# A change to a kernel

A Trainium2 kernel in Tile for eight cores. Each change is traced through the code before it is run; then its result is given, and at the end why.

## The inputs

From the reference program:

~~~python
kernel_name = 'mk_conv_preact_d2_conv_nchw512_r2_0f2770'
~~~

The reference program's inputs, by name, type and shape, before any split over the cores:

~~~text
x: bfloat16 [2, 256, 32, 32]
L0_conv_norm_w: bfloat16 [256]
L0_conv_norm_b: bfloat16 [256]
L0_conv_in_proj_w: bfloat16 [1024, 256]
L0_conv_conv_w: bfloat16 [512, 1, 4]
L0_conv_conv_b: bfloat16 [512]
L0_conv_x_proj_w: bfloat16 [48, 512]
L0_conv_dt_proj_w: bfloat16 [512, 16]
L0_conv_dt_proj_b: bfloat16 [512]
L0_conv_A_log: bfloat16 [512, 16]
L0_conv_D: bfloat16 [512]
L0_conv_out_proj_w: bfloat16 [256, 512]
L1_conv_qkv_w: bfloat16 [768, 256]
L1_conv_dw_w: bfloat16 [768, 1, 5, 5]
L1_conv_pw_w: bfloat16 [96, 8, 8]
L1_conv_proj_w: bfloat16 [256, 512]
L1_conv_bn_gamma: bfloat16 [256]
L1_conv_bn_beta: bfloat16 [256]
L1_conv_bn_mean: bfloat16 [256]
L1_conv_bn_var: bfloat16 [256]
~~~

## The kernel

This version passes the check below.

~~~python
import numpy as np
import ml_dtypes
import concourse.bass as bass
from concourse import mybir
from concourse.libnrt import PhysicalAddress, logical_to_physical_core_id
from concourse.replica_groups import get_dma_mask_from_physical
F32 = mybir.dt.float32
BF16 = mybir.dt.bfloat16
ACT = mybir.ActivationFunctionType
ALU = mybir.AluOpType
GROUP = ("core_b", "hbm")
TOKENS = 1024
FRONT = 512
SCAN = [(0, 512), (512, 384), (896, 128)]
BLOCKS = 16
SKEW = 6
DECAY = 2
POOL_PAIRS = [{1, 3}, {0, 2, 4}, {0, 1, 2, 3, 4}]
ENGINES = {mybir.EngineType.PE, mybir.EngineType.DVE, mybir.EngineType.Activation, mybir.EngineType.Pool}
def input_shard_spec():
    return {
        "x": ("core_a", None, None, None),
        "L0_conv_conv_w": (GROUP, None, None),
        "L0_conv_conv_b": (GROUP,),
        "L0_conv_x_proj_w": (None, GROUP),
        "L0_conv_dt_proj_w": (GROUP, None),
        "L0_conv_dt_proj_b": (GROUP,),
        "L0_conv_A_log": (GROUP, None),
        "L0_conv_D": (GROUP,),
        "L1_conv_qkv_w": (GROUP, None),
        "L1_conv_dw_w": (GROUP, None, None, None),
        "L1_conv_pw_w": (GROUP, None, None),
    }
def _tables():
    p = np.arange(128)
    ident = np.eye(128)
    gather = (np.arange(248)[None, :] == p[:, None] // 16 + 120).astype(np.float64)
    bd8 = (p[:, None] // 8 == p[None, :] // 8).astype(np.float64)
    hm = (p[:, None] // 8 == np.arange(16)[None, :]).astype(np.float64)
    center = np.concatenate([ident - 1 / 256, np.full((128, 128), -1 / 256)], axis=1)
    fold = (p[:, None] % 64 == np.arange(64)[None, :]).astype(np.float64)
    early = np.concatenate([ident, center, gather, bd8, hm, fold], axis=1).astype(ml_dtypes.bfloat16)
    k = np.arange(96)
    head, part, chan = k // 24, (k % 24) // 8, k % 8
    q = np.arange(128)
    late = []
    for m in range(2):
        for c in range(2):
            want = np.where(q < 64, *[(1, 2), (2, 0)][m])
            match = (4 * c + head[:, None] == (q[None, :] % 64) // 8) & (part[:, None] == want[None, :])
            late += [match, match & (chan[:, None] == q[None, :] % 8)]
    place = (head[:, None] == np.arange(32)[None, :] // 8) & (chan[:, None] == np.arange(32)[None, :] % 8)
    late = np.concatenate(late + [place], axis=1).astype(ml_dtypes.bfloat16)
    gm = (bd8 / 8192).astype(np.float32)
    rep = np.zeros((8, 128, 128))
    for core in range(8):
        mine = (p // 64 == core // 4)[:, None]
        rep[core] = mine * (p[:, None] % 16 == p[None, :] % 16)
    return early, late, gm, rep.astype(ml_dtypes.bfloat16)
def kernel(tc, ins, outs):
    nc = tc.nc
    early_np, late_np, gm_np, rep_np = _tables()
    tabs = {k: nc.inline_tensor(v, name=k + "_tab") for k, v in [("early", early_np), ("late", late_np), ("gm", gm_np), ("rep", rep_np)]}
    with (
        tc.sbuf_pool(name="per", bufs=1) as per,
        tc.sbuf_pool(name="work", bufs=2) as work,
        tc.psum_pool(name="ps", bufs=2) as psum,
    ):
        dtr = [per.tile([128, FRONT], F32, name=f"dtr{k}") for k in range(2)]
        bcr = [per.tile([128, 2 * FRONT], BF16, name=f"bcr{k}") for k in range(2)]
        last = len(SCAN) - 1
        yr = [per.tile([128, 8, n if k == last else n // 8], BF16, name=f"yr{k}") for k, (_, n) in enumerate(SCAN)]
        xs = [per.tile([128, 8, 2, n // 8], BF16, name=f"xs{k}") for k, (_, n) in enumerate(SCAN[:last])]
        x2g = [per.tile([128, 8, 2, 2, n // 8], BF16, name=f"x2g{k}") for k, (_, n) in enumerate(SCAN[:last])]
        stg = [per.tile([128, 8, 8], F32, name=f"stg{k}") for k in range(last)]
        x2r = per.tile([128, 8, 2, 128], BF16, name="x2r")
        attr = per.tile([128, 8, 128], BF16, name="attr")
        finr = per.tile([128, 2, 2, TOKENS], BF16, name="finr")
        landing = dict(dtr=dtr, bcr=bcr, yr=yr, xs=xs, x2g=x2g, stg=stg, x2r=x2r, attr=attr, finr=finr)
        received = [t[:] for t in dtr + bcr + yr + xs + x2g + stg + [x2r, attr, finr]]
        with tc.collective(replica_groups=[list(range(8))], shared_outs=received, sems=3 * len(SCAN) + 6) as cc:
            sems = list(cc.sems)
            def exchange(*pairs, **pattern):
                sem = sems.pop()
                inc = sum(cc.remote_dma_broadcast_einops(dst, src, remote_sem=sem, **pattern) for dst, src in pairs)
                cc.wait_inc(sem, inc, acquire=[dst for dst, _ in pairs])
            def collect(pieces):
                slots = [sems.pop() for _ in pieces]
                for arm in tc.SwitchCoreId([mybir.EngineType.Pool]):
                    first = arm.logical - arm.logical % 8
                    phys = [logical_to_physical_core_id(first + r, arm.node_id_4) for r in range(8)]
                    masks = [get_dma_mask_from_physical(p, phys[0]) for p in phys]
                    root = PhysicalAddress.from_phys(phys[0], node_id=arm.node_id_4)
                    me = arm.logical % 8
                    for (src, land), sem in zip(pieces, slots):
                        cc.remote_dma(land[:, 128 * me : 128 * me + 128], src, remote_sem=sem, pid=root.pnc, routing_id=root.rid, dma_engine_mask=masks[me])
                    if me == 0:
                        for (_, land), sem in zip(pieces, slots):
                            cc.wait_inc(sem, sum(m.bit_count() for m in masks), acquire=[land])
            with tc.manual_schedule(engines=ENGINES):
                _body(tc, nc, ins, outs[0], tabs, per, work, psum, exchange, collect, **landing)
def _body(tc, nc, ins, out, tabs, per, work, psum, exchange, collect, dtr, bcr, yr, xs, x2g, stg, x2r, attr, finr):
    V, S, G, T = nc.vector, nc.scalar, nc.gpsimd, nc.tensor
    def bank(tag, dtype=F32):
        width = 512 if dtype == F32 else 1024
        return psum.tile([128, width], dtype, name="b" + tag, tag=tag, bufs=1 if tag in "yz" else 2)
    xall = per.tile([128, 2, TOKENS], BF16, name="xall")
    xt = [xall[:, c, :] for c in range(2)]
    xsrc = ins["x"][0].rearrange("c h w -> c (h w)")
    nc.sync.dma_start(out=xt[0], in_=xsrc[0:128, :])
    S.dma_start(out=xt[1], in_=xsrc[128:256, :])
    early = per.tile([128, tabs["early"].shape[1]], BF16, name="early")
    nc.sync.dma_start(out=early[:], in_=tabs["early"][:, :])
    cuts = np.cumsum([0, 128, 256, 248, 128, 16, 64])
    ident, center, gath, bd8, hm, fold = [early[:, a:b] for a, b in zip(cuts[:-1], cuts[1:])]
    rows_a = per.tile([7, 128], BF16, name="rows_a")
    for k, name in enumerate(["norm_w", "norm_b"]):
        G.dma_start(out=rows_a[2 * k : 2 * k + 2, :], in_=ins["L0_conv_" + name][:].rearrange("(c p) -> c p", p=128))
    for k, name in enumerate(["conv_b", "dt_proj_b", "D"]):
        G.dma_start(out=rows_a[4 + k : 5 + k, :], in_=ins["L0_conv_" + name][:].unsqueeze(0))
    cw = per.tile([128, 4], BF16, name="cw")
    G.dma_start(out=cw[:], in_=ins["L0_conv_conv_w"][:, 0, :])
    gm = per.tile([128, 128], F32, name="gm")
    nc.sync.dma_start(out=gm[:], in_=tabs["gm"][:, :])
    pid = nc.sync.partition_id()
    wi = per.tile([128, 2, 256], BF16, name="wi")
    wi_src = ins["L0_conv_in_proj_w"][:, :].rearrange("(s q p) c -> q p s c", s=2, q=4)
    nc.sync.dma_start(out=wi[:], in_=wi_src[bass.ds(pid % 4, 1)].rearrange("a p s c -> (a p) s c"))
    wx = per.tile([48, 128], BF16, name="wx")
    nc.sync.dma_start(out=wx[:], in_=ins["L0_conv_x_proj_w"][:, :])
    rep = per.tile([128, 128], BF16, name="rep")
    nc.sync.dma_start(out=rep[:], in_=tabs["rep"][bass.ds(pid, 1), :, :].rearrange("a p c -> (a p) c"))
    wdt = per.tile([128, 16], BF16, name="wdt")
    nc.sync.dma_start(out=wdt[:], in_=ins["L0_conv_dt_proj_w"][:, :])
    alog = per.tile([16, 128], BF16, name="alog")
    nc.sync.dma_start(out=alog[:], in_=ins["L0_conv_A_log"][:, :].rearrange("(k d) n -> k (d n)", k=16))
    wo = per.tile([128, 2, 512], BF16, name="wo")
    nc.sync.dma_start(out=wo[:], in_=ins["L0_conv_out_proj_w"][:, :].rearrange("(c p) d -> p c d", p=128))
    late = per.tile([96, tabs["late"].shape[1]], BF16, name="late")
    nc.sync.dma_start(out=late[:], in_=tabs["late"][:, :])
    dwn = per.tile([96, 2, 25], BF16, name="dwn")
    pwn = per.tile([96, 2, 8], BF16, name="pwn")
    nc.sync.dma_start(out=dwn[:], in_=ins["L1_conv_dw_w"][:, 0, :, :].rearrange("(c p) a b -> p c (a b)", c=2))
    nc.sync.dma_start(out=pwn[:], in_=ins["L1_conv_pw_w"][:, :, :].rearrange("(c g) o i -> (g o) c i", c=2))
    wq = per.tile([96, 2, 256], BF16, name="wq")
    nc.sync.dma_start(out=wq[:], in_=ins["L1_conv_qkv_w"][:, :].rearrange("(c p) d -> p c d", p=96))
    rows_b = per.tile([8, 128], BF16, name="rows_b")
    for k, name in enumerate(["gamma", "beta", "mean", "var"]):
        nc.sync.dma_start(out=rows_b[2 * k : 2 * k + 2, :], in_=ins["L1_conv_bn_" + name][:].rearrange("(c p) -> c p", p=128))
    wp = per.tile([128, 2, 4, 2, 64], BF16, name="wp")
    for c in range(2):
        for g in range(2):
            nc.sync.dma_start(
                out=wp[:, c, :, 1 - g, :],
                in_=ins["L1_conv_proj_w"][128 * c : 128 * c + 128, 256 * g : 256 * g + 256].rearrange("p (j i) -> p j i", j=4))
    eps = per.tile([128, 1], F32, name="eps")
    V.memset(eps[:], 1e-5)
    tiny = per.tile([128, 1], F32, name="tiny")
    V.memset(tiny[:], 1e-15)
    half = per.tile([128, 8], F32, name="half")
    V.memset(half[:], -0.5)
    preload = per.tile([128, 1], F32, name="preload")
    euler = per.tile([128, 16], F32, name="euler")
    V.memset(euler[:], float(np.e))
    ones = per.tile([128, 1], BF16, name="ones")
    V.memset(ones[:], 1.0 / 256.0)
    blank = per.tile([128, 512], BF16, name="blank")
    V.memset(blank[:], 0.0)
    xin = per.tile([128, TOKENS + 4], BF16, name="xin")
    V.memset(xin[:, 0:4], 0.0)
    V.memset(finr[:, :, 0, :].bitcast(F32), 0.0)
    warm = per.tile([128, 2], F32, name="warm")
    S.activation(warm[:, 0:1], eps[:], ACT.Abs_reciprocal_sqrt, bias=eps[:])
    grp, grp_v, grp_s, grp_g = [e.snap(e.partition_id() // 4) for e in [T, V, S, G]]
    def heat(n, tag="z", width=512):
        t = bank(tag)
        for _ in range(n):
            T.matmul(t[:, 0:width], blank[:, 0:128], blank[:, 0:width], start=True, stop=True)
    def put(t, views):
        col = 0
        for v in views:
            rows, width = v.shape[0], v.free_size()
            T.transpose(t[0:width, col : col + rows], v, ident[0:rows, 0:rows])
            col += rows
    def inverse_std(dst, var, table):
        m = var.shape[0]
        if table:
            S.activation(dst, var, ACT.Abs_reciprocal_sqrt, bias=eps[0:m, :])
        else:
            V.tensor_scalar(var, var, 0.0, 1e-5, ALU.max, ALU.add)
            G.tensor_tensor(dst, var, half[0:m, 0 : var.free_size()], ALU.pow)
    def group_sum(g, stats, first, final):
        T.matmul(g[:, 0:4], gm[:], stats, start=first, stop=final)
    def group_scale(g, name):
        var = per.tile([128, 2], F32, name=name + "v")
        mean = per.tile([128, 2], F32, name=name + "m")
        V.tensor_copy(mean[:], g[:, 0:2])
        V.tensor_tensor(var[:], g[:, 0:2], mean[:], ALU.mult)
        V.tensor_tensor(var[:], g[:, 2:4], var[:], ALU.subtract)
        scale = per.tile([128, 2], F32, name=name + "s")
        inverse_std(scale[:], var[:], True)
        shift = per.tile([128, 2], F32, name=name + "t")
        return mean, scale, shift
    def group_shift(mean, scale, shift):
        V.scalar_tensor_tensor(shift[:], mean[:], -1.0, scale[:], ALU.mult, ALU.mult)
    def token_stats(src, sq, n):
        nb = n // 128
        st = bank("g")
        for w, pair in enumerate([src, sq]):
            for b in range(nb):
                for c in range(2):
                    T.matmul(st[:, nb * w + b : nb * w + b + 1], pair[c][:, 128 * b : 128 * b + 128], ones[:], start=(c == 0), stop=(c == 1))
        return st
    def token_scale(st, n, table, dst):
        m, nb = min(n, 128), max(n // 128, 1)
        var = work.tile([128, 4], F32, name="lnv")
        v = var[0:m, 0:nb]
        V.tensor_copy(v, st[0:m, 0:nb])
        yield
        V.tensor_tensor(v, v, v, ALU.mult)
        yield
        V.tensor_tensor(v, st[0:m, nb : 2 * nb], v, ALU.subtract)
        inverse_std(dst, v, table)
    def run(*steps):
        live = list(steps)
        while live:
            live = [g for g in live if next(g, live) is not live]
    def spread(cols, n):
        bc = bank("g")
        for b in range(n // 128):
            T.matmul(bc[:, 128 * b : 128 * b + 128], cols[:, b : b + 1].to_broadcast([128, 128]), ident, start=True, stop=True)
        return bc
    def centered(src, mats, n, tags):
        res = [bank(tag) for tag in tags]
        for o in range(2):
            for c in range(2):
                T.matmul(res[o][:, 0:n], mats(o, c), src[c], start=(c == 0), stop=(c == 1))
        return res
    img = [per.tile([128, 36, 36], BF16, name=f"img{m}") for m in range(2)]
    vT = per.tile([128, 8, 130], BF16, name="vT")
    taps = [per.tile([128, 25, 32], BF16, name=f"taps{m}") for m in range(2)]
    bnf = per.tile([128, 4, 2], F32, name="bnf")
    small = {}
    for m in range(2):
        G.memset(img[m][:], 0.0)
    G.memset(vT[:, :, 128:130], 1.0)
    G.memset(finr[:, :, 1, :].bitcast(F32), 0.0)
    heat(7)
    xg = [per.tile([128, TOKENS], BF16, name=f"xg{c}") for c in range(2)]
    xc = per.tile([128, TOKENS], BF16, name="xc")
    sz = per.tile([128, TOKENS], BF16, name="sz")
    st1 = per.tile([128, 5], F32, name="st1")
    for c in range(2):
        V.tensor_scalar(xg[c][:], xt[c], 1.0, 0.0, ALU.mult, ALU.add, accum_out=st1[:, c : c + 1])
        part = slice(0, TOKENS if c == 0 else TOKENS // 2)
        S.activation((xc if c == 0 else sz)[:, part], xt[c][:, part], ACT.Square, accum_out=st1[:, 2 + c : 3 + c])
    half_x = xt[1][:, TOKENS // 2 :]
    V.scalar_tensor_tensor(xin[:, 4 + TOKENS // 2 :], half_x, 1.0, half_x, ALU.mult, ALU.mult, accum_out=st1[:, 4:5])
    g = bank("g")
    group_sum(g, st1[:, 0:4], True, False)
    T.matmul(g[:, 3:4], gm[:], st1[:, 4:5], start=False, stop=True)
    m1, s1, _ = group_scale(g, "g1")
    heat(3)
    t = bank("y", BF16)
    put(t, [rows_a[:]])
    vec = per.tile([128, 7], F32, name="vec")
    vecb = per.tile([128, 7], BF16, name="vecb")
    S.copy(vecb[:], t[:, 0:7])
    S.copy(vec[:], t[:, 0:7])
    tw = bank("dt")
    for c in range(2):
        T.matmul(tw[:, 128 * c : 128 * c + 128], vecb[:, c : c + 1].to_broadcast([128, 128]), ident, start=True, stop=True)
    wrow = per.tile([128, 2, 128], BF16, name="wrow")
    S.copy(wrow[:].rearrange("p a b -> p (a b)"), tw[:, 0:256])
    cmat = per.tile([128, 2, 2, 128], BF16, name="cmat")
    for o in range(2):
        for c in range(2):
            G.tensor_tensor(cmat[:, o, c, :], wrow[:, o, :], center[:, 0:128] if o == c else center[:, 128:256], ALU.mult)
    bounds = per.tile([128, 2, 2], F32, name="bounds")
    G.tensor_scalar(bounds[:, 0, :], vec[:, 2:4], -1.0, -10.0, ALU.mult, ALU.add)
    G.tensor_scalar(bounds[:, 1, :], vec[:, 2:4], -1.0, 10.0, ALU.mult, ALU.add)
    wiT = per.tile([128, 4, 128], BF16, name="wiT")
    t = bank("y", BF16)
    put(t, [wi[:, s, 128 * c : 128 * c + 128] for s in range(2) for c in range(2)])
    S.copy(wiT[:].rearrange("p a b -> p (a b)"), t[:, 0:512])
    cdiag = per.tile([128, 5, 128], BF16, name="cdiag")
    cwf = per.tile([128, 4], F32, name="cwf")
    G.tensor_copy(cwf[:], cw[:])
    for k in range(4):
        G.tensor_scalar(cdiag[:, k, :], ident, cwf[:, k : k + 1], None, ALU.mult)
    bin_ = per.tile([128, 2], F32, name="bin")
    wxT = per.tile([128, 48], BF16, name="wxT")
    dtp = [per.tile([16, FRONT], F32, name=f"dtp{k}") for k in range(2)]
    bcp = [per.tile([16, 2, FRONT], BF16, name=f"bcp{k}") for k in range(2)]
    fr = [slice(FRONT * k, FRONT * k + FRONT) for k in range(2)]
    sq, pu, pz, st, bc, xl = {}, {}, {}, {}, {}, {}
    def apply_group(k):
        for c in range(2):
            V.tensor_scalar(xg[c][:, fr[k]], xt[c][:, fr[k]], m1[:, c : c + 1], s1[:, c : c + 1], ALU.subtract, ALU.mult)
        for c in range(2):
            V.tensor_scalar(xg[c][:, fr[k]], xg[c][:, fr[k]], 10.0, -10.0, ALU.min, ALU.max)
    def square(k):
        sq[k] = [work.tile([128, FRONT], BF16, name="sq", bufs=4) for _ in range(2)]
        for c in range(2):
            S.activation(sq[k][c][:], xg[c][:, fr[k]], ACT.Square)
    def stats(k):
        st[k] = token_stats([xg[c][:, fr[k]] for c in range(2)], [q[:] for q in sq[k]], FRONT)
    def normalize(k):
        xl[k] = []
        for o in range(2):
            v = work.tile([128, FRONT], BF16, name=f"xl{o}")
            xl[k].append(v)
            V.tensor_tensor(v[:], pu[k][o][:], rrow[k][:], ALU.mult)
            yield
            V.tensor_scalar(v[:], v[:], bounds[:, 0, o : o + 1], bounds[:, 1, o : o + 1], ALU.max, ALU.min)
            yield
    rrow = {}
    def row(k):
        bc = spread(invb[k], FRONT)
        rrow[k] = work.tile([128, FRONT], BF16, name="rrow")
        S.copy(rrow[k][:], bc[:])
    def in_proj(k, s):
        for c in range(2):
            T.matmul(pz[k][s][:], wiT[:, 2 * s + c, :], xl[k][c][:], start=(c == 0), stop=(c == 1))
    def causal_conv(k, tag):
        pc = bank(tag)
        for j in range(4):
            T.matmul(pc[:], cdiag[:, j, :], xin[:, 1 + fr[k].start + j : 1 + fr[k].stop + j], start=(j == 0), stop=(j == 3))
        return pc
    def x_proj(k):
        pd = [bank(tag) for tag in "yzg"]
        for w in range(3):
            T.matmul(pd[w][0:16, :], wxT[:, 16 * w : 16 * w + 16], xc[:, fr[k]], start=True, stop=True)
        return pd
    def send_front(k):
        exchange((dtr[k][:], dtp[k][:]), (bcr[k][:], bcp[k][:].rearrange("p a f -> p (a f)")), repeat="R p f -> S (R p) f")
    invb = [per.tile([128, 4], BF16, name=f"invb{k}") for k in range(2)]
    apply_group(0)
    square(0)
    apply_group(1)
    heat(3)
    stats(0)
    pu[0] = centered([xg[c][:, fr[0]] for c in range(2)], lambda o, c: cmat[:, o, c, :], FRONT, ["dx", "dx"])
    run(token_scale(st[0], FRONT, True, invb[0][:]))
    sq[1] = [work.tile([128, FRONT], BF16, name="sq", bufs=4) for _ in range(2)]
    for c in range(2):
        V.tensor_tensor(sq[1][c][:], xg[c][:, fr[1]], xg[c][:, fr[1]], ALU.mult)
    row(0)
    t = bank("y")
    for s in range(2):
        for c in range(2):
            T.matmul(t[:, s : s + 1], wiT[:, 2 * s + c, :], vecb[:, 2 + c : 3 + c], start=(c == 0), stop=(c == 1))
    V.tensor_copy(bin_[:], t[:, 0:2])
    t = bank("y", BF16)
    put(t, [wx[:]])
    V.tensor_copy(wxT[:], t[:, 0:48])
    stats(1)
    pu[1] = centered([xg[c][:, fr[1]] for c in range(2)], lambda o, c: cmat[:, o, c, :], FRONT, ["dt", "dt"])
    S.activation(warm[:, 1:2], rrow[0][:, 0:1], ACT.Silu)
    run(normalize(0), token_scale(st[1], FRONT, False, invb[1][:]))
    sel = per.tile([128, 128, 16], BF16, name="sel")
    G.tensor_copy(sel[:], ident.unsqueeze(2).to_broadcast([128, 128, 16]))
    wdr = per.tile([128, 8, 16], BF16, name="wdr")
    G.tensor_copy(wdr[:], wdt[:].unsqueeze(1).to_broadcast([128, 8, 16]))
    G.tensor_scalar(cdiag[:, 4, :], ident, vec[:, 6:7], None, ALU.mult)
    masked = [per.tile([96, 2, 16, 8], BF16, name=f"pwm{m}") for m in range(2)]
    tap_lhs = [[late[:, 256 * (2 * m + c) : 256 * (2 * m + c) + 256] for c in range(2)] for m in range(2)]
    for m in range(2):
        for c in range(2):
            G.tensor_tensor(masked[m][:, c], pwn[:, c].unsqueeze(1).to_broadcast([96, 16, 8]), tap_lhs[m][c][:, 0:128].rearrange("p (a b) -> p a b", b=8), ALU.mult)
    heat(2)
    pz[0] = [bank("dx") for _ in range(2)]
    in_proj(0, 0)
    V.tensor_scalar(xin[:, 4 : 4 + FRONT], pz[0][0][:], bin_[:, 0:1], None, ALU.add)
    in_proj(0, 1)
    row(1)
    pc = causal_conv(0, "y")
    S.activation(xc[:, fr[0]], pc[:], ACT.Silu, bias=vec[:, 4:5])
    run(normalize(1))
    pz[1] = [bank("dt") for _ in range(2)]
    pd = x_proj(0)
    S.copy(dtp[0][:], pd[0][0:16, :])
    V.tensor_copy(bcp[0][:, 0, :], pd[1][0:16, :])
    S.copy(bcp[0][:, 1, :], pd[2][0:16, :])
    send_front(0)
    in_proj(1, 0)
    V.tensor_scalar(xin[:, 4 + FRONT : 4 + 2 * FRONT], pz[1][0][:], bin_[:, 0:1], None, ALU.add)
    in_proj(1, 1)
    for k in range(2):
        S.activation(sz[:, fr[k]], pz[k][1][:], ACT.Silu, bias=bin_[:, 1:2])
    own = per.tile([128, 1], F32, name="own")
    V.tensor_reduce(own[:], rep[:, 0:16], mybir.AxisListType.X, ALU.add)
    t = bank("g", BF16)
    put(t, [wdr[:].rearrange("p a b -> p (a b)"), alog[:]])
    wdT = per.tile([128, 128], F32, name="wdT")
    V.tensor_scalar(wdT[:], t[:, 0:128], own[:], None, ALU.mult)
    nega = per.tile([128, 16], F32, name="nega")
    V.tensor_scalar(nega[:], t[:, 128:144], 82.5, None, ALU.min)
    G.tensor_tensor(nega[:], euler[:], nega[:], ALU.pow)
    G.tensor_scalar(nega[:], nega[:], -1.0, None, ALU.mult)
    pc = causal_conv(1, "z")
    S.activation(xc[:, fr[1]], pc[:], ACT.Silu, bias=vec[:, 4:5])
    S.activation(warm[:, 1:2], xc[:, TOKENS - 1 :], ACT.Softplus)
    for m in range(2):
        pt = bank("g")
        for c in range(2):
            T.matmul(pt[:, 0:32], masked[m][:, c].rearrange("p a b -> p (a b)"), late[:, 1024:1056], start=(c == 0), stop=(c == 1))
        for c in range(2):
            T.matmul(pt[:, 32:57], tap_lhs[m][c][:, 128:256], dwn[:, c, :], start=(c == 0), stop=(c == 1))
        small[m] = per.tile([128, 57], BF16, name=f"taps{m}s")
        V.tensor_copy(small[m][:], pt[:, 0:57])
    def make_taps(m):
        G.tensor_tensor(taps[m][:], small[m][:, 0:32].unsqueeze(1).to_broadcast([128, 25, 32]), small[m][:, 32:57].unsqueeze(2).to_broadcast([128, 25, 32]), ALU.mult)
    woT = per.tile([128, 4, 256], BF16, name="woT")
    wqT = per.tile([128, 2, 192], BF16, name="wqT")
    wqq = per.tile([128, 2, 128], BF16, name="wqq")
    wpT = per.tile([128, 4, 256], BF16, name="wpT")
    bns = per.tile([128, 2, 2], F32, name="bns")
    def late_weights():
        for dst, src in [(woT, lambda c, j: wo[:, c, 128 * j : 128 * j + 128]), (wpT, lambda c, j: wp[:, c, j].rearrange("p g i -> p (g i)"))]:
            for c in range(2):
                t = bank("g", BF16)
                put(t, [src(c, j) for j in range(4)])
                yield
                S.copy(dst[:, :, 128 * c : 128 * c + 128], t[:, 0:512].rearrange("p (j o) -> p j o", j=4))
        for c in range(2):
            t = bank("g", BF16)
            put(t, [wq[:, r, 128 * c : 128 * c + 128] for r in range(2)])
            yield
            src = t[:, 0:192].rearrange("p (h s i) -> p s h i", h=8, s=3)
            for s in range(2):
                S.copy(wqT[:, c, 64 * s : 64 * s + 64].rearrange("p (h i) -> p h i", h=8), src[:, s + 1])
                S.copy(wqq[:, c, 64 * s : 64 * s + 64].rearrange("p (h i) -> p h i", h=8), src[:, 2 - 2 * s])
        t = bank("g", BF16)
        put(t, [rows_b[:]])
        yield
        S.copy(bnf[:].rearrange("p a b -> p (a b)"), t[:, 0:8])
    dt = per.tile([128, TOKENS], BF16, name="dt")
    dtx = per.tile([128, TOKENS], BF16, name="dtx")
    brep = per.tile([128, TOKENS], BF16, name="brep")
    crep = per.tile([128, TOKENS], BF16, name="crep")
    def spread_bc(k):
        pr = [bank("g") for _ in range(2)]
        for w in range(2):
            T.matmul(pr[w][:], rep[:], bcr[k][:, w * FRONT : w * FRONT + FRONT], start=True, stop=True)
        return pr
    def steps_dt(k):
        pdt = bank("dt")
        T.matmul(pdt[:], wdT[:], dtr[k][:], start=True, stop=True)
        S.activation(dt[:, fr[k]], pdt[:], ACT.Softplus, bias=vec[:, 5:6])
    selw = sel[:].rearrange("p a b -> p (a b)")
    yg = per.tile([128, TOKENS], BF16, name="yg")
    x2 = per.tile([128, 2, TOKENS], BF16, name="x2")
    st2 = per.tile([128, len(SCAN), 4], F32, name="st2")
    oc = per.tile([128, 2, 128], BF16, name="oc")
    x2s = [per.tile([128, 2, 2, n // 8], BF16, name=f"x2s{k}") for k, (_, n) in enumerate(SCAN[:-1])]
    sts = [per.tile([128, 2, 4], F32, name=f"sts{k}") for k in range(len(SCAN) - 1)]
    last = len(SCAN) - 1
    def hold(n):
        for _ in range(1 if done_exp else 1 + n):
            yield
    def layer_tail(k):
        lo, n = SCAN[k]
        f = n // 8
        m = n if k == last else 2 * f
        po = bank("g")
        for c in range(2):
            for j in range(4):
                if k == last:
                    y = yr[k][:, bass.ds(grp * 4 + j, 1), :].rearrange("p a f -> p (a f)")
                else:
                    y = yr[k][:].rearrange("p (b j) f -> p b j f", b=2)[:, :, j, :]
                T.matmul(po[:, c * m : c * m + m], woT[:, j, 128 * c : 128 * c + 128], y, start=(j == 0), stop=(j == 3))
        yield from hold(1)
        V.tensor_scalar(oc[:, :, 0:m], po[:, 0 : 2 * m].rearrange("p (c f) -> p c f", c=2), 10.0, -10.0, ALU.min, ALU.max)
        yield from hold(3)
        q = work.tile([128, 2, 128], BF16, name="sq3")
        S.activation(q[:, :, 0:m], oc[:, :, 0:m], ACT.Square)
        yield
        st = bank("g")
        for w, src in enumerate([oc, q]):
            for c in range(2):
                T.matmul(st[0:m, w : w + 1], src[:, c, 0:m], ones[:], start=(c == 0), stop=(c == 1))
        mid = bank("g")
        for o in range(2):
            for c in range(2):
                T.matmul(mid[:, o * m : o * m + m], center[:, 0:128] if o == c else center[:, 128:256], oc[:, c, 0:m], start=(c == 0), stop=(c == 1))
        yield from hold(1)
        inv = work.tile([128, 1], BF16, name="lni")
        yield from token_scale(st, m, bool(done_exp), inv[0:m, :])
        yield from hold(3)
        bc = bank("g")
        T.matmul(bc[:, 0:m], inv[0:m, :].to_broadcast([m, 128]), ident[0:m, 0:m], start=True, stop=True)
        yield from hold(1)
        r = work.tile([128, 128], BF16, name="rrow2")
        S.copy(r[:, 0:m], bc[:, 0:m])
        if not done_exp:
            yield
        o2 = work.tile([128, 2, 128], BF16, name="o2")
        V.tensor_tensor(o2[:, :, 0:m], mid[:, 0 : 2 * m].rearrange("p (c f) -> p c f", c=2), r[:, 0:m].unsqueeze(1).to_broadcast([128, 2, m]), ALU.mult)
        if not done_exp:
            yield
        V.tensor_scalar(o2[:, :, 0:m], o2[:, :, 0:m], -10.0, None, ALU.max)
        pieces = []
        for c in range(2):
            if k == last:
                pieces.append((o2[:, c, 0:m], xt[c][:, lo : lo + n], x2[:, c, lo : lo + n], st2[:, k, c : c + 1], st2[:, k, 2 + c : 3 + c]))
            for b in range(2 if k < last else 0):
                pieces.append((o2[:, c, b * f : b * f + f], xs[k][:, 4 * b, c, :], x2s[k][:, b, c, :], sts[k][:, b, c : c + 1], sts[k][:, b, 2 + c : 3 + c]))
        for src, res, dst, acc, _ in pieces:
            V.scalar_tensor_tensor(dst, src, 10.0, res, ALU.min, ALU.add, accum_out=acc)
        yield "sums"
        yield from hold(2)
        for c, (_, _, dst, _, squares) in enumerate(pieces):
            q = work.tile([128, 128], BF16, name="sq2")
            if done_exp and (c or k < last):
                V.scalar_tensor_tensor(q[:, 0 : dst.free_size()], dst, 1.0, dst, ALU.mult, ALU.mult, accum_out=squares)
            else:
                S.activation(q[:, 0 : dst.free_size()], dst, ACT.Square, accum_out=squares)
        if k < last:
            flat = lambda t: t.rearrange("p b c f -> p (b c f)")
            exchange(
                (x2g[k][:].rearrange("p r b c f -> p r (b c f)"), flat(x2s[k][:])),
                (stg[k][:], sts[k][:].rearrange("p b x -> p (b x)")), repeat="R p f -> S p R f")
    def early_x2(k, g):
        return x2g[k][:, :, bass.ds(g, 1), :, :].rearrange("p r a c f -> p r (a c) f")
    blocks = [(k, i) for k in range(len(SCAN)) for i in range(BLOCKS)]
    pairs = {(k, j): per.tile([128, 2, SCAN[k][1]], BF16, name=f"h{k}_{j}") for k in range(2) for j in range(BLOCKS // 2)}
    for j in range(BLOCKS // 2):
        pairs[2, j] = pairs[0, j]
    hs = {(k, i): pairs[k, i // 2][:, i % 2, 0 : SCAN[k][1]] for k, i in blocks}
    py, left, aa, bs, us, ws = {}, {}, {}, {}, {}, {}
    spill = tc.dram_tile([128, TOKENS], BF16, name="spill")
    def spill_dtx(k):
        nc.sync.dma_start(out=spill[:, fr[k]], in_=dtx[:, fr[k]])
    def feed_b(k, i, direct=False):
        lo, n = SCAN[k]
        spread = k == 0 and i < 6
        pair = k, i - i % 2
        if i % 2 == 0:
            bs[pair] = work.tile([128, 2, 512], BF16, name="bb", bufs=SKEW // 2 + 2)
            if not direct:
                us[pair] = work.tile([128, 2, 512], BF16, name="u", bufs=3)
        b = bs[pair]
        if spread:
            p2 = bank("dx")
            T.matmul(p2[:, 0:n], selw[:, 128 * i : 128 * i + 128], dtx[:, lo : lo + n], start=True, stop=True)
            if direct:
                V.tensor_tensor(b[:, i % 2, 0:n], p2[:, 0:n], brep[:, lo : lo + n], ALU.mult)
                return
            S.copy(us[pair][:, i % 2, 0:n], p2[:, 0:n])
        else:
            nc.sync.dma_start(
                out=us[pair][:, i % 2, 0:n],
                in_=spill[8 * i : 8 * i + 8, lo : lo + n].unsqueeze(1).to_broadcast([8, 16, n]))
        if spread and i < 4:
            G.tensor_tensor(b[:, i % 2, 0:n], us[pair][:, i % 2, 0:n], brep[:, lo : lo + n], ALU.mult)
        elif i % 2:
            G.tensor_tensor(b[:, :, 0:n], us.pop(pair)[:, :, 0:n], brep[:, lo : lo + n].unsqueeze(1).to_broadcast([128, 2, n]), ALU.mult)
    def feed_a(k, i):
        lo, n = SCAN[k]
        p1 = bank("dt")
        T.matmul(p1[:, 0:n], selw[:, 128 * i : 128 * i + 128], dt[:, lo : lo + n], start=True, stop=True)
        a = work.tile([128, 512], F32, name="a", bufs=SKEW - DECAY + 2)
        S.activation(a[:, 0:n], p1[:, 0:n], ACT.Exp, scale=nega[:, i : i + 1])
        aa[k, i] = a
    def scan(k, i):
        n = SCAN[k][1]
        a, b = aa[k, i], bs[k, i - i % 2][:, i % 2, :]
        init = 0.0 if k == 0 else hs[k - 1, i][:, SCAN[k - 1][1] - 1 :]
        V.tensor_tensor_scan(hs[k, i], a[:, 0:n], b[:, 0:n], init, ALU.mult, ALU.add)
    def weigh(k, i):
        lo, n = SCAN[k]
        pool = i // 2 in POOL_PAIRS[k]
        w = work.tile([128, 2, 512], BF16, name="wg" if pool else "w", bufs=2 if pool else 3)
        (G if pool else V).tensor_tensor(w[:, :, 0:n], pairs[k, i // 2][:, :, 0:n], crep[:, lo : lo + n].unsqueeze(1).to_broadcast([128, 2, n]), ALU.mult)
        for q in range(2):
            ws[k, i - 1 + q] = w[:, q, 0:n]
    def gather(k, i):
        lo, n = SCAN[k]
        if k not in py:
            py[k] = bank("yz"[k % 2])
            left[k] = BLOCKS
            T.matmul(py[k][:, 0:n], cdiag[:, 4, :], xc[:, lo : lo + n], start=True, stop=False)
        left[k] -= 1
        T.matmul(py[k][:, 0:n], gath[:, 120 - 8 * i : 248 - 8 * i], ws.pop((k, i)), start=False, stop=(left[k] == 0))
    def gate(k):
        lo, n = SCAN[k]
        y = yg[:, lo : lo + n]
        V.tensor_tensor(y, py[k][:, 0:n], sz[:, lo : lo + n], ALU.mult)
        if k == last:
            exchange((yr[k][:], y), repeat="R p f -> S p R f")
        else:
            exchange((yr[k][:], y.rearrange("p (s f) -> p s f", s=8)), rearrange="R p S f -> S p R f")
    weights = late_weights()
    tails, due, done_exp = {}, {}, []
    make_taps(0)
    make_taps(1)
    steps_dt(0)
    pr = spread_bc(0)
    V.tensor_copy(brep[:, fr[0]], pr[0][:])
    S.activation(preload[:], brep[:, 0:1], ACT.Exp, scale=0.0)
    pd = x_proj(1)
    V.tensor_copy(dtp[1][:], pd[0][0:16, :])
    V.tensor_tensor(dtx[:, fr[0]], dt[:, fr[0]], xc[:, fr[0]], ALU.mult)
    spill_dtx(0)
    for i in range(2):
        feed_b(0, i, True)
    V.tensor_copy(crep[:, fr[0]], pr[1][:])
    total = len(blocks) + SKEW + 1
    for step in range(total):
        at = lambda d: blocks[step - d] if 0 <= step - d < len(blocks) else None
        closing = at(SKEW + 1) and at(SKEW + 1)[1] == BLOCKS - 1
        if closing:
            for d in range(SKEW + 9, SKEW, -1):
                if at(d) in ws:
                    gather(*at(d))
        if step == 0:
            for i in range(DECAY):
                feed_a(0, i)
        if at(0):
            if step >= 2:
                feed_b(*at(0))
        if at(DECAY) and step >= 2 * DECAY:
            feed_a(*at(DECAY))
            if at(DECAY) == blocks[-1]:
                S.activation(warm[:, 0:1], aa[blocks[-1]][:, 0:1], ACT.Abs_reciprocal_sqrt, bias=eps[:])
                done_exp.append(True)
        if at(SKEW):
            scan(*at(SKEW))
        if at(SKEW + 1) and at(SKEW + 1)[1] % 2 and at(SKEW + 1)[1] < BLOCKS - 1:
            weigh(*at(SKEW + 1))
        if at(SKEW) and at(SKEW)[1] == BLOCKS - 1:
            weigh(*at(SKEW))
        if at(SKEW) and at(SKEW)[1] == BLOCKS - 1:
            for d in range(SKEW + 8, SKEW + 1, -1):
                if at(d) in ws:
                    gather(*at(d))
                    if at(d)[0] < last:
                        heat(1, "dx")
        elif not closing:
            for d in [SKEW + 7, SKEW + 4]:
                if at(d) in ws and (at(d)[1] // 2 in POOL_PAIRS[at(d)[0]]) == (d == SKEW + 7):
                    gather(*at(d))
        if closing and at(SKEW + 1)[0] == last:
            gate(last)
        if at(SKEW + 2) and at(SKEW + 2)[0] < last and at(SKEW + 2)[1] == BLOCKS - 1:
            k = at(SKEW + 2)[0]
            gate(k)
            tails[k], due[k] = layer_tail(k), step + [5, 5][k]
        if step == 5:
            S.copy(bcp[1][:, 0, :], pd[1][0:16, :])
        if step == 6:
            S.copy(bcp[1][:, 1, :], pd[2][0:16, :])
            send_front(1)
        if step == 5:
            exchange(*[(xs[k][:], xall[:, :, lo : lo + n].rearrange("p c (s f) -> p c s f", s=8)) for k, (lo, n) in enumerate(SCAN[:-1])], rearrange="R p c S f -> S p R c f")
        if step == 10:
            pr = spread_bc(1)
            S.copy(brep[:, fr[1]], pr[0][:])
            S.copy(crep[:, fr[1]], pr[1][:])
        if step == 13:
            steps_dt(1)
        if step == 15:
            V.tensor_tensor(dtx[:, fr[1]], dt[:, fr[1]], xc[:, fr[1]], ALU.mult)
            spill_dtx(1)
        if step > 16:
            next(weights, None)
        if at(SKEW) and at(SKEW)[0] > 0:
            heat(1, "dx", [0, 512, 384][at(SKEW)[0]])
        for k in tails:
            if due[k] <= step < total - 2:
                next(tails[k], None)
                if k == 0:
                    next(tails[k], None)
    for _ in weights:
        pass
    for k in range(last - 1):
        run(tails[k])
    first, final = tails[last - 1], layer_tail(last)
    while next(first) != "sums":
        pass
    heat(3, "y")
    next(final)
    heat(3, "y")
    next(final)
    run(first)
    for _ in range(2):
        next(final)
    heat(2, "y")
    for _ in range(3):
        next(final)
    for k in range(last):
        V.tensor_reduce(st2[:, k, :], stg[k][:, :, bass.ds(grp_v * 4, 4)].rearrange("p r x -> p x r"), mybir.AxisListType.X, ALU.add)
    while next(final) != "sums":
        pass
    g2 = bank("dx")
    for k in range(last):
        group_sum(g2, st2[:, k, :], k == 0, False)
    heat(5, "y")
    run(final)
    group_sum(g2, st2[:, last, :], False, True)
    G.tensor_scalar(bns[:, 0, :], bnf[:, 3, :], 1e-5, None, ALU.add)
    G.tensor_tensor(bns[:, 0, :], bns[:, 0, :], half[:, 0:2], ALU.pow)
    G.tensor_tensor(bns[:, 0, :], bns[:, 0, :], bnf[:, 0, :], ALU.mult)
    G.tensor_tensor(bns[:, 1, :], bnf[:, 2, :], bns[:, 0, :], ALU.mult)
    G.tensor_tensor(bns[:, 1, :], bnf[:, 1, :], bns[:, 1, :], ALU.subtract)
    for k in range(last):
        lo, n = SCAN[k]
        for c in range(2):
            G.tensor_copy(x2[:, c, lo : lo + n].rearrange("p (r f) -> p r f", r=8), early_x2(k, grp_g)[:, :, c, :])
    exchange((x2r[:], x2[:].rearrange("p c (s f) -> p c s f", s=8)), rearrange="R p c S f -> S p R c f")
    m2, s2, t2 = group_scale(g2, "g2")
    heat(6, "dt")
    xn = xg
    qall = dtx
    kT = per.tile([128, 8, 128], BF16, name="kT")
    def scale_group(k):
        lo, n = SCAN[k]
        for c in range(2):
            dst = xn[c][:, lo : lo + n]
            src = x2[:, c, lo : lo + n]
            if k < last:
                dst, src = dst.rearrange("p (r f) -> p r f", r=8), early_x2(k, grp_v)[:, :, c, :]
            V.tensor_scalar(dst, src, m2[:, c : c + 1], s2[:, c : c + 1], ALU.subtract, ALU.mult)
    def project(m, k, tag):
        pq = bank(tag)
        for c in range(2):
            T.matmul(pq[:], (wqT, wqq)[m][:, c, 0:128], xn[c][:, 512 * k : 512 * k + 512], start=(c == 0), stop=(c == 1))
        dst = img[m][:, 2 + 16 * k : 18 + 16 * k, 2:34]
        src = pq[:].rearrange("p (a b) -> p a b", a=16)
        if k > m:
            V.tensor_copy(dst, src)
        else:
            S.copy(dst, src)
        return pq
    def conv(image, banks, split=1):
        stride = 2 * split
        for step in range(-(-25 // stride)):
            for r, m in image.items():
                for c in range(4):
                    tap = stride * step + 2 * (r // 2) * (split - 1) + c // 2
                    if tap >= 25:
                        continue
                    dy, dx = divmod(tap, 5)
                    y0 = 16 * (c % 2) + dy
                    T.matmul(
                        banks[r][32 * c : 32 * c + 32, :].rearrange("p (a b) -> p a b", a=16),
                        taps[m][32 * r : 32 * r + 32, tap, :],
                        img[m][32 * r : 32 * r + 32, y0 : y0 + 16, dx : dx + 32],
                        start=(step == 0), stop=(tap + stride >= 25), tile_position=(32 * r, 32 * c),
                    )
    def evacuate(banks, name, spare=()):
        parts = []
        for r, b in enumerate(banks):
            part = spare[r] if r < len(spare) else per.tile([128, 512], BF16, name=f"part{name}{r}")
            if r % 2:
                S.copy(part[:], b[:])
            else:
                V.tensor_copy(part[:], b[:])
            parts.append(part)
        return parts
    def turn(parts, tag):
        pk = bank(tag)
        for r in range(2):
            for b in range(4):
                col = 128 * b + 64 * r
                for w in range(r, len(parts), 2):
                    T.matmul(pk[:, col : col + 64], parts[w][:, 128 * b : 128 * b + 128], fold, start=(w == r), stop=(w + 2 >= len(parts)))
        return pk[:].rearrange("p (b r z i) -> p z b r i", b=4, r=2, z=2)
    def lanes(t, z):
        return t[:, 4 * z : 4 * z + 4, 0:64].rearrange("p b (r i) -> p b r i", r=2)
    def agg_query(k):
        pa = bank("dt")
        for r in range(2):
            T.matmul(pa[32 * r : 32 * r + 32, :], fold[:, 32 * k : 32 * k + 32], pq[r][:], start=True, stop=True, tile_position=(0, 32 * r))
        S.activation(qall[0:64, 512 * k : 512 * k + 512], pa[0:64, :], ACT.Relu)
    scale_group(0)
    project(0, 0, "dx")
    own_q = [project(1, 0, "y")]
    for k in range(1, len(SCAN)):
        scale_group(k)
    project(0, 1, "dx")
    own_q.append(project(1, 1, "z"))
    for k in range(2):
        pk = bank("g")
        for b in range(4):
            for c in range(2):
                T.matmul(pk[:, 128 * b : 128 * b + 128], xn[c][:, 128 * (4 * k + b) : 128 * (4 * k + b) + 128], wqT[:, c, 0:128], start=(c == 0), stop=(c == 1))
        pv = pk[:].rearrange("p (b c) -> p b c", b=4)
        V.tensor_scalar(kT[:, 4 * k : 4 * k + 4, 64:128], pv[:, :, 0:64], 0.0, None, ALU.max)
        S.copy(vT[:, 4 * k : 4 * k + 4, 64:128], pv[:, :, 64:128])
    for k in range(2):
        S.activation(qall[64:128, 512 * k : 512 * k + 512], own_q[k][64:128, :], ACT.Relu)
    bx = [bank(tag) for tag in ["dx", "dx", "dt", "dt"]]
    conv({0: 0, 1: 0, 2: 1, 3: 1}, bx)
    pk_ = evacuate(bx[0:2], "k")
    pq = evacuate(bx[2:4], "q")
    bv = [bank(tag) for tag in ["g", "g", "y", "z"]]
    conv({0: 1, 1: 1, 2: 0, 3: 0}, bv, split=2)
    pv_ = evacuate(bv, "v", [t[:, fr[k]] for t in (sz, yg) for k in range(2)])
    pv = turn(pk_, "dx")
    for z in range(2):
        V.tensor_scalar(lanes(kT, z), pv[:, z], 0.0, None, ALU.max)
    for k in range(2):
        agg_query(k)
    pv = turn(pv_, "y")
    pks = bank("z")
    for b in range(8):
        T.matmul(pks[:, 0:2], kT[:, b, :], vT[:, b, 128:130], start=(b == 0), stop=(b == 7))
    ks = per.tile([128, 1], F32, name="ks")
    V.tensor_copy(ks[:], pks[:, 0:1])
    ksm = per.tile([128, 128], BF16, name="ksm")
    V.tensor_scalar(ksm[:], bd8, ks[:], None, ALU.mult)
    S.copy(lanes(vT, 0), pv[:, 0])
    V.tensor_copy(lanes(vT, 1), pv[:, 1])
    att = xc
    pden, pn, root = [bank("dx") for _ in range(2)], [], []
    T.matmul(pden[0][:], ksm[:], qall[:, 0:512], start=True, stop=True)
    pvk = bank("z")
    for b in range(8):
        T.matmul(pvk[:, 0:128], kT[:, b, :], vT[:, b, 0:128], start=(b == 0), stop=(b == 7))
    T.matmul(pden[1][:], ksm[:], qall[:, 512:1024], start=True, stop=True)
    vk = per.tile([128, 128], BF16, name="vk")
    V.tensor_tensor(vk[:], pvk[:, 0:128], bd8, ALU.mult)
    for k in range(2):
        pn.append(bank("dt"))
        T.matmul(pn[k][:], vk[:], qall[:, 512 * k : 512 * k + 512], start=True, stop=True)
    for k in range(2):
        root.append(work.tile([128, 512], F32, name="root"))
        S.activation(root[k][:], pden[k][:], ACT.Abs_reciprocal_sqrt, bias=tiny[:])
    V.tensor_tensor(root[0][:], root[0][:], root[0][:], ALU.mult)
    S.activation(root[1][:], root[1][:], ACT.Square)
    for k in range(2):
        V.tensor_tensor(att[:, 512 * k : 512 * k + 512], pn[k][:], root[k][:], ALU.mult)
    xb = per.tile([128, 2, 2, 128], BF16, name="xb")
    exchange((attr[:], att[:].rearrange("p (s f) -> p s f", s=8)), rearrange="R p S f -> S p R f")
    for b in range(2):
        for c in range(2):
            V.tensor_scalar(xb[:, b, c, :], x2r[:, 4 * b, c, :], bns[:, 1, c : c + 1], None, ALU.add)
    heat(8, "dx")
    fin = per.tile([128, 2, 2, 128], BF16, name="fin")
    for b in range(2):
        for c in range(2):
            pf = bank("g" if b == 0 else "yz"[c])
            for j in range(4):
                T.matmul(pf[:, 0:128], wpT[:, j, 128 * c : 128 * c + 128], attr[:, 4 * b + j, :], start=(j == 0), stop=(j == 3))
            V.scalar_tensor_tensor(fin[:, b, c, :], pf[:, 0:128], bns[:, 0, c : c + 1], xb[:, b, c, :], ALU.mult, ALU.add)
    collect([(fin[:, b, c, :], finr[:, b, c, :]) for b in range(2) for c in range(2)])
    for b in range(2):
        for c in range(2):
            nc.sync.dma_start(out=out[b, 128 * c : 128 * c + 128].rearrange("c h w -> c (h w)"), in_=finr[:, b, c, :])
~~~

## The check

Each version is built for the chip and then run in the instruction-level simulator with its race detector on. The run must end, and the outputs must be finite and agree with the reference within bounds. A version can fail by a data race, a semaphore race, a deadlock, NaN or inf, wrong values, a read of memory that it has not written, or a refusal by the build. The simulator fills memory that was never written with NaN and refuses most reads of bytes that still belong to an earlier tile. Tile gives a tile its slot at its first write; tiles of one tag take their slots in the order in which the code first writes them, while other ready work may be reordered; a deadlock over slots is found when the kernel is built.

## Change 1, to the kernel above

~~~diff
--- before.py
+++ after.py
@@ -168,7 +168,6 @@
     V.memset(blank[:], 0.0)
     xin = per.tile([128, TOKENS + 4], BF16, name="xin")
     V.memset(xin[:, 0:4], 0.0)
-    V.memset(finr[:, :, 0, :].bitcast(F32), 0.0)
     warm = per.tile([128, 2], F32, name="warm")
     S.activation(warm[:, 0:1], eps[:], ACT.Abs_reciprocal_sqrt, bias=eps[:])
     grp, grp_v, grp_s, grp_g = [e.snap(e.partition_id() // 4) for e in [T, V, S, G]]
@@ -244,7 +243,6 @@
     for m in range(2):
         G.memset(img[m][:], 0.0)
     G.memset(vT[:, :, 128:130], 1.0)
-    G.memset(finr[:, :, 1, :].bitcast(F32), 0.0)
     heat(7)
     xg = [per.tile([128, TOKENS], BF16, name=f"xg{c}") for c in range(2)]
     xc = per.tile([128, TOKENS], BF16, name="xc")
@@ -792,6 +790,7 @@
         S.copy(vT[:, 4 * k : 4 * k + 4, 64:128], pv[:, :, 64:128])
     for k in range(2):
         S.activation(qall[64:128, 512 * k : 512 * k + 512], own_q[k][64:128, :], ACT.Relu)
+    V.memset(finr[:].bitcast(F32), 0.0)
     bx = [bank(tag) for tag in ["dx", "dx", "dt", "dt"]]
     conv({0: 0, 1: 0, 2: 1, 3: 1}, bx)
     pk_ = evacuate(bx[0:2], "k")
~~~

### Trace

1. The diff, hunk by hunk.
   - Hunk 1 removes `V.memset(finr[:, :, 0, :].bitcast(F32), 0.0)`, the zeroing of the c=0 half of `finr` on VectorE at start.
   - Hunk 2 removes `G.memset(finr[:, :, 1, :].bitcast(F32), 0.0)`, the c=1 half on GpSimd at start.
   - Hunk 3 adds `V.memset(finr[:].bitcast(F32), 0.0)` after the two Relu writes into `qall[64:128]` and before `bx` is taken. It touches SBUF only: no bank, no pool tag, no explicit semaphore.

2. Coverage and legality. `finr` is `[128, 2, 2, TOKENS]` BF16, so 2*2*1024*2 = 8192 bytes per partition. As F32 the view is `[128, 2, 2, 512]`, or 2048 words, contiguous. The removed pair covered c=0 and c=1 for both b, 1024 words each, so the same 2048 words are zeroed. VectorE may write SBUF, and the last dimension of 1024 BF16 halves exactly. Space does not change, since `finr` is still one tile in `per` with bufs=1.

3. Who reads `finr`, and is every byte written first? The readers are the four final `nc.sync.dma_start(... in_=finr[:, b, c, :])`, run on all eight cores. Only the core with `me == 0` receives data; the other seven send out what the memset left. No line between the old and new positions reads `finr`. On cores 1 to 7 the added memset precedes the output DMA in the program, and Tile orders that write before the read. No unwritten byte is read.

4. Could a piece arrive at core 0 before core 0's late memset? This is the real danger: `collect` on core 3, for example, writes `land[:, 384:512]` into core 0's SBUF, and that core's local dependencies say nothing about core 0's VectorE. A late memset would wipe the piece or race with it. The chain has to be followed backwards from the send.
   - Core 3 sends `fin[:, b, c, :]`, written by `V.scalar_tensor_tensor(fin[:, b, c, :], pf[:, 0:128], ...)`.
   - `pf` comes from matmuls reading `attr[:, 4 * b + j, :]`, with 4b+j running 0..3 for b=0 and 4..7 for b=1.
   - `attr` is acquired by `cc.wait_inc(sem, inc, acquire=...)` inside `exchange((attr[:], att...))`, where `inc` is the full count returned for the broadcast. It therefore includes core 0's contribution.

5. Does core 0's contribution to `attr` come after its memset? It sends `att`, written by `V.tensor_tensor(att[:, 512 * k : 512 * k + 512], pn[k][:], root[k][:], ALU.mult)` for k=0 and 1. Both stand on VectorE after the added memset, and `manual_schedule(engines=ENGINES)` names DVE, so the written order is kept. The Trainium skill's PSUM page calls VectorE's queue strict FIFO and says that engine-attached updates fire on instruction completion.

6. Is queue order enough for the memset's bytes to have landed? The Vector engine page warns that a same-engine read after a write can be stale without a semaphore, with one intervening DVE op among the measured remedies. Here many VectorE ops lie between: the evacuation copies, `lanes(kT, z)`, `ks`, `ksm`, `lanes(vT, 1)`, `vk`, a `root` product. `ksm` reads `ks[:]`, written by `V.tensor_copy(ks[:], pks[:, 0:1])` just before; that dependency on VectorE's own progress is one Tile synchronises, and the memset is earlier than `ks`. So memset, `ks`, `ksm`, `att`, core 0's send, core 3's wait, `fin`, core 3's write form one chain. It holds for each sender 1 to 7; core 0's own piece is also ordered locally by its VectorE.

7. Does the c=1 half lose anything by moving from GpSimd to VectorE? Its former order came from the Pool queue; now it shares the chain of step 6, with one instruction for both halves.

8. Neighbours. Before the memset VectorE wrote `kT[..., 64:128]`; after it, it copies out `bx[0]` into a part tile. Neither overlaps `finr`, and no wait in the memset depends on a later instruction, so no cycle appears. The removed memsets stood beside `xin[:, 0:4]`, `vT[:, :, 128:130]` and `img`, which keep their own writers. `warm` still uses `eps`, set earlier.

9. Weighing. The riskiest new access is the late zeroing of core 0's `finr` against remote pieces. It is closed by `exchange((attr[:], ...))`: every sender must first receive core 0's `att`, computed on VectorE after the memset. Coverage, legality and slots are unchanged. The forecast is that the version passes.

Verdict before the run: it passes the check (chance of passing: 93 in 100).

### Result

The version passed the check.

## Why change 1 passed

A near version failed with a data race:

~~~text
concourse.bass_interp.WorkerRaceCondition: Worker process crashed during simulation: 1 (exit code 1)
Worker 1 raised bass_rust.RaceCondition: Multi-core race on finr_118: prior op issued by core 0, current op issued by core 0 (detected on core 0)
WRITE(finr_118) without proper synchronization with prior op WRITE(finr_118) which is core 0 Pool instruction #82, but this WRITE is only synchronized with core 0 Pool instructions through #81.
Prior Instruction I-1328 :  PL Memset out=[dt.float32@finr_118_set:[[2048, 128], [1, 2048]]] mode=Const constant=0  update:S[Pool_88]++1 layer=timed_kernel
[cut]
~~~

From that version to this one:

~~~diff
--- before.py
+++ after.py
@@ -709,5 +709,4 @@
             G.tensor_copy(x2[:, c, lo : lo + n].rearrange("p (r f) -> p r f", r=8), early_x2(k, grp_g)[:, :, c, :])
     exchange((x2r[:], x2[:].rearrange("p c (s f) -> p c s f", s=8)), rearrange="R p c S f -> S p R c f")
-    G.memset(finr[:].bitcast(F32), 0.0)
     m2, s2, t2 = group_scale(g2, "g2")
     heat(6, "dt")
@@ -792,4 +791,5 @@
     for k in range(2):
         S.activation(qall[64:128, 512 * k : 512 * k + 512], own_q[k][64:128, :], ACT.Relu)
+    V.memset(finr[:].bitcast(F32), 0.0)
     bx = [bank(tag) for tag in ["dx", "dx", "dt", "dt"]]
     conv({0: 0, 1: 0, 2: 1, 3: 1}, bx)
~~~

The weak place is the ordering of the late zeroing of core 0's `finr` against the pieces that `collect` writes there. Nothing in the code makes those remote writes wait for a local memset as such; they wait for their sources.

In this version the memset is a VectorE instruction, and `fin` is written later on VectorE by `V.scalar_tensor_tensor(fin[:, b, c, :], ...)`. Core 0's own send must wait for that completion, which covers the memset. A peer needs `attr`, whose acquire makes the matmuls wait for the full count, core 0's `att` included; `V.tensor_tensor(att[...], pn[k][:], root[k][:], ALU.mult)` also follows the memset on VectorE.

The near version had `G.memset(finr[:].bitcast(F32), 0.0)` after the `x2r` exchange. Its message names that memset, Pool #82, and a core 0 write of `finr` synchronized only through #81. Apart from that memset, the only write of `finr` that core 0 issues in the code is its own `cc.remote_dma`, so that is the write; #81 is likely the last `G.tensor_copy` into `x2`. No printed consumer ahead of that write waited for a Pool result at or after #82, and being earlier on the queue did not count.

The rule, shown by the message: off TensorE, an engine's issued-earlier write is ordered only when a later wait or an explicit drain covers its completion.

On a chip. No chip run of this version is shown, and a pass in the simulator leaves that open.

The trace in hindsight. The forecast was right. Steps 4 to 6 decided it: each sender needs `att` or `fin`, both made on VectorE after the memset. The counts hold: 2*2*1024*2 = 8192 bytes, 2048 words, and `384:512` for core 3.

Step 7 is false where it says "Its former order came from the Pool queue". The near version's memset also stood on Pool ahead of `collect` and still raced. The start memset was protected by waits on later Pool results, such as `x2` written by `G.tensor_copy`.

Step 5 rests partly on unseen `manual_schedule` behaviour. The pass settles, for the simulator, the doubt about early arrival raised in step 4.

To carry over. When moving the initialisation of a buffer that remote cores write, check that each sender's write, the receiver's own included, is ordered behind the completion of that initialisation by semaphore waits or an explicit drain, for example because its data depends on a result the initialising engine completes later; place on the queue is not enough.
